# A change to a kernel

A Trainium2 kernel in raw Bass. Each change is traced through the code before it is run; then its result is given, and at the end why.

## The inputs

From the reference program:

~~~python
kernel_name = 'mk_gnn_preln_d2_gnn_r32_5f2463'
~~~

The reference program's inputs, by name, type and shape:

~~~text
x: float32 [3125, 128]
src: int32 [103125]
dst: int32 [103125]
edge_weight: float32 [103125]
L0_gnn_W_S_w: float32 [128, 128]
L0_gnn_W_S_b: float32 [128]
L0_gnn_W_N_w: float32 [128, 128]
L0_gnn_W_N_b: float32 [128]
L1_gnn_Wq: float32 [128, 128]
L1_gnn_bq: float32 [128]
L1_gnn_Wk: float32 [128, 128]
L1_gnn_bk: float32 [128]
L1_gnn_Wv: float32 [128, 128]
L1_gnn_bv: float32 [128]
L1_gnn_Ws: float32 [128, 128]
L1_gnn_bs: float32 [128]
~~~

## The kernel

This version passes the check below. Parts that the changes do not touch are left out, as marked.

~~~python
from contextlib import ExitStack
import numpy as np
import concourse.bass as bass
from concourse import mybir
ALU = mybir.AluOpType
ACT = mybir.ActivationFunctionType
AX = mybir.AxisListType.X
F32 = mybir.dt.float32
BF16 = mybir.dt.bfloat16
I32 = mybir.dt.int32
P = 128
N = 3125
D = 128
E = 103125
NT = -(-N // P)
NP = NT * P
# ... lines 17 to 27 left out
QN = 32
NQ = NP // (2 * QN)
NB = -(-NQ // 4)
NW = 2 * NB
WG = [(0, 4), (4, 6), (10, 6), (16, 6), (22, 4)]
KEYS = 2 * NT
GP = 8
NG = QN // GP
FIELDS = 5
F_KEY, F_LO, F_W = 0, 1, 2
assert sum(n for _, n in WG) == NW and all(n % 2 == 0 for _, n in WG)
# ... lines 39 to 51 stand in the diff
LOOP_FROM, LOOPS = 3, (NT - 4) // RING
LOOP_TO = LOOP_FROM + LOOPS * RING
STEPS = NT + 3
assert sum(n for _, n in SG) == NT and NSG % 2 == 0 and LOOP_TO < NT
TG = [(a, min(4, NT - a)) for a in range(0, NT, 4)]
FD = 640
NF = NP // FD
FH = FD // 2
def build_gnn(nc, x, dst, dst_next, dst_rows, samples, src, edge_weight, ids, consts, slow_iota,
              ws_t, wn_t, wq, wk, wv, wskip, b_s, b_n, bq, bk, bv, b_skip, out):
    outer = ExitStack()
    with outer:
        def sem(name):
            return outer.enter_context(nc.semaphore(name))
        def sb(stack, name, shape, dt=F32):
            return stack.enter_context(nc.sbuf_tensor(name, shape, dt))
        records = nc.dram_tensor("records", (EP + TAIL, REC), BF16).ap()
        gt = nc.dram_tensor("gt", (NT, P, NT, P), F32).ap()
        wt = nc.dram_tensor("wt", (NT, P, NT, P), F32).ap()
        bank = [outer.enter_context(nc.psum_tensor(f"bank{i}", [P, 2, 512], F32)) for i in range(4)]
        def ps(i):
# ... lines 73 to 79 stand in the diff
        bcol = sb(outer, "bcol", [P, 4])
        brow = sb(outer, "brow", [P, 3, D])
        ident = sb(outer, "ident", [P, P])
# ... lines 83 to 85 left out
        rstd = sb(outer, "rstd", [P, NT])
        flag = sb(outer, "flag", [1, 1], I32)
        eps_col = sb(outer, "eps_col", [P, 1])
        WS_, WN_, WQ_, WK_, WV_, WX_ = range(6)
        kt3 = kT[:].rearrange("p (t f) -> p t f", t=NT)
        hT3 = hT[:].rearrange("p (t f) -> p t f", t=NT)
        qt3 = qT[:].rearrange("p (t f) -> p t f", t=NT)
        stage_end = sem("stage_end")
        s_samp, s_dst, s_src, s_w, s_const, s_x, s_wts = (
            sem(n) for n in ("s_samp", "s_dst", "s_src", "s_w", "s_const", "s_x", "s_wts"))
# ... lines 96 to 113 left out
        s_init = sem("s_init")
        s_tab = sem("s_tab")
        s_var = sem("s_var")
        s_std = sem("s_std")
        s_xn = sem("s_xn")
        s_tp = sem("s_tp")
        s_hT = sem("s_hT")
        s_hn = sem("s_hn")
# ... lines 122 to 129 stand in the diff
        s1 = ExitStack()
        win_stack = ExitStack()
        xt = sb(win_stack, "xt", [P, FIELDS, NB * P], BF16)
        lo_tab = sb(win_stack, "lo_tab", [P, P, QN], BF16)
        key_tab = sb(win_stack, "key_tab", [P, KEYS, QN], BF16)
        ctab = sb(s1, "ctab", [P, 2 * P + KEYS])
# ... lines 136 to 165 left out
        s2 = ExitStack()
        oh_lo = sb(s2, "oh_lo", [P, 2, P, QN], BF16)
# ... lines 168 to 173 stand in the diff
        f_src = sb(s2f, "f_src", [P, EC])
# ... lines 175 to 181 left out
        s2f.close()
# ... lines 183 to 210 stand in the diff
        mbc = sb(s4, "mbc", [P, 2, P])
        rden = sb(s4, "rden", [P, 2, 1])
        pre = sb(s4, "pre", [P, 2, D])
# ... lines 214 to 220 stand in the diff
        sub_done, exp_done, p_done, num_ready, rd_ready, pre_ready = (
            sem(n) for n in ("sub_done", "exp_done", "p_done", "num_ready", "rd_ready", "pre_ready"))
        pos_ready, pos_step, elu_exp, out_ready = (sem(n) for n in ("pos_ready", "pos_step", "elu_exp", "out_ready"))
        out_st = [sem("out_st0"), sem("out_st1")]
# ... lines 225 to 230 left out
            return xin[:, :, f, :].rearrange("p b (s e) -> p b s e", s=2)
# ... lines 232 to 237 stand in the diff
            sp.dma_start(ctab[:], consts).then_inc(s_const, 16)
            sp.dma_start(nid[:], ids).then_inc(s_const, 16)
# ... lines 240 to 251 left out
            for i, b in enumerate((b_n, bv, b_skip)):
                sp.dma_start(brow[:, i, :], b.rearrange("(a f) -> a f", a=1).to_broadcast([P, D])).then_inc(s_wts, 16)
            sp.wait_ge(s_rec, 1)
# ... lines 255 to 268 stand in the diff
                sp.dma_start(f_w[:], edge_weight.rearrange("(p c) -> p c", p=P)).then_inc(fs_load, 16)
                sp.dma_start(f_dnum[:], slow_iota).then_inc(fs_load, 16)
                fq = FD // P
                with sp.Fori(0, NF) as c:
                    with sp.Fori(0, NT) as h:
                        sp.wait_ge(fs_ev, (c * NT + h) * 4 + 8)
                        for table, k in ((gt, 0), (wt, 1)):
                            sp.dma_start(
                                table[bass.ds(c * fq, fq), :, bass.ds(h, 1), :].rearrange("b p h n -> p (b h) n"),
# ... lines 278 to 310 stand in the diff
                    rows = min(P, N - t * P)
# ... lines 312 to 319 stand in the diff
                    store_rows(i * RING + k, k % 2)
            for t in range((NT - 5) // RING * RING, NT):
# ... lines 322 to 325 left out
        def _(pool):
            pool.memset(xs[:, NT - 1, :], 0.0).then_inc(s_x0, 1)
            pool.memset(ones[:], 1.0).then_inc(s_init, 1)
# ... lines 329 to 335 stand in the diff
                for k in range(a, a + n):
                    pool.indirect_dma_start(chunk[:, k, :], None, dst_rows,
                                            bass.IndirectOffsetOnAxis(first_i[:, k:k + 1], 0)).then_inc(s_chunk[g], 16)
# ... lines 339 to 346 left out
            end_stage(pool, 1)
# ... lines 348 to 360 stand in the diff
                for a, n in SG:
                    part = sm[:, v, a * P:(a + n) * P].rearrange("p (h d) -> p h d", d=P)
# ... lines 363 to 382 left out
            for t in range(LOOP_TO, STEPS):
                pool_step(t, t % RING, (t - 3) // 2)
        @block.scalar
# ... lines 386 to 392 stand in the diff
            for g, (a, n) in enumerate(WG):
                act.wait_ge(s_chunk[g], 16 * n)
                nc.scalar.copy(chunk_f[:, a:a + n, :], chunk[:, a:a + n, :]).then_inc(s_cast, 1)
# ... lines 396 to 404 left out
            for n, (a, k) in enumerate(TG):
                for t in range(a, a + k):
# ... lines 407 to 417 stand in the diff
                               ps(4 + b % 2).bitcast(BF16)[:, 0:FIELDS * P].rearrange("p (f n) -> p f n", f=FIELDS)
                               ).then_inc(s_xtev, 1)
# ... lines 420 to 425 stand in the diff
                with act.Fori(0, NF) as c:
                    with act.Fori(0, NT) as h:
                        act.wait_ge(fs_mm, c * NT + h + 1)
                        act.wait_ge(fs_free, c * NT + h + 1)
                        for a in range(2):
# ... lines 431 to 479 stand in the diff
                    w, s = (v - 1) % RING, t - 1
                    act.wait_ge(mb_ready, s + 1)
                    act.wait_ge(sub_done, s * NSG + NSG)
# ... lines 483 to 505 left out
        def _(dve):
            steps = [0]
            def step(ins):
                ins.then_inc(v_step, 1)
                steps[0] += 1
                dve.wait_ge(v_step, steps[0])
# ... lines 512 to 515 left out
            for g, (a, n) in enumerate(WG):
# ... lines 517 to 521 left out
                dve.wait_ge(v_step, steps[0])
# ... lines 523 to 529 stand in the diff
            dve.wait_ge(s_src, 16)
            step(V.tensor_scalar(t_i[:], src_i[:], P - 1, None, ALU.bitwise_and))
# ... lines 532 to 540 left out
            def layernorm(k):
                step(V.tensor_reduce(mean[:], xs[:], AX, ALU.add))
                step(V.tensor_scalar(mean[:], mean[:], 1.0 / D, None, ALU.mult))
                step(V.tensor_tensor(kt3, xs[:], mean[:].unsqueeze(2).to_broadcast([P, NT, D]), ALU.subtract))
                step(V.tensor_tensor(qt3, kt3, kt3, ALU.mult))
                V.tensor_reduce(rstd[:], qt3, AX, ALU.add).then_inc(s_var, 1)
                dve.wait_ge(s_std, k)
                step(V.reciprocal(mean[:], rstd[:]))
                V.tensor_tensor(kt3, kt3, mean[:].unsqueeze(2).to_broadcast([P, NT, D]), ALU.mult).then_inc(s_xn, 1)
# ... lines 550 to 564 left out
            dve.wait_ge(s_std, 1)
# ... lines 566 to 573 stand in the diff
                V.tensor_tensor(hv[:, a:a + k, 0:D], ps(2 + n % 2)[:, 0:k * D].rearrange("p (t f) -> p t f", f=D),
                                brow[:, 0:1, :].to_broadcast([P, k, D]), ALU.add).then_inc(s_hnev, 1)
# ... lines 576 to 587 left out
            V.tensor_reduce(badsum[:], bad[:], AX, ALU.add).then_inc(s_bad, 1)
            dve.wait_ge(s_badsum, 1)
            V.tensor_scalar(flag[:], ps(6)[0:1, 0:1], 1.0, None, ALU.min).then_inc(s_flag, 1)
# ... lines 591 to 596 stand in the diff
# ... lines 597 to 604 left out
                with dve.Fori(0, NF):
                    with dve.Fori(0, NT):
                        with dve.Fori(0, EC) as t:
# ... lines 608 to 612 left out
                            V.tensor_scalar(f_od[:, 1, :], f_dnum[:], f_dst[:, bass.ds(t, 1)], f_w[:, bass.ds(t, 1)],
                                            ALU.is_equal, ALU.mult).then_inc(fs_oh, 1)
# ... lines 615 to 654 stand in the diff
                dve.wait_ge(s_ready, t * NSG + g + 1)
                V.tensor_tensor(sm[:, v, a * P:(a + n) * P], score_bank(g)[:, 0:n * P],
# ... lines 657 to 710 left out
            for t in range(LOOP_TO, STEPS):
                dve_step(t, t % RING, t // RING)
# ... lines 713 to 725 stand in the diff
                if n >= 2:
                    pe.wait_ge(s_hT, n - 1)
                for j in range(k):
                    ins = T.transpose(ps(n % 2)[:, j * P:(j + 1) * P], kt3[:, a + j, :], ident[:])
                ins.then_inc(s_tp, 1)
            pe.wait_ge(s_wts, 16 * 12)
            for n, (a, k) in enumerate(TG):
# ... lines 733 to 735 left out
                for j in range(k):
# ... lines 737 to 742 stand in the diff
                    if b >= 2:
                        pe.wait_ge(s_xtev, b - 1)
                    for f in range(FIELDS):
# ... lines 746 to 756 stand in the diff
# ... lines 757 to 764 left out
                with pe.Fori(0, NF) as c:
                    with pe.Fori(0, NT) as h:
                        edge_column(True, c * NT + h)
# ... lines 768 to 842 stand in the diff
                pe.wait_ge(masked, t * NSG + g + 1)
                for j in range(n):
                    ins = T.matmul(score_bank(g)[:, j * P:(j + 1) * P], kT[:, (a + j) * P:(a + j + 1) * P],
                                   qT[:, bass.ds(t * P, P)], start=True, stop=True)
                ins.then_inc(s_ready, 1)
            def values(t, v, g):
                a, n = SG[g]
                pe.wait_ge(p_done, RING * NSG + t * NSG + g + 1)
# ... lines 851 to 857 stand in the diff
            def pe_step(t, v):
                now, before, two = live(t), live(t - 1), live(t - 2)
# ... lines 860 to 930 left out
~~~

## The check

Each version is built for the chip and then run in the instruction-level simulator with its race detector on. The run must end, and the outputs must be finite and agree with the reference within bounds. A version can fail by a data race, a semaphore race, a deadlock, NaN or inf, wrong values, a read of memory that it has not written, or a refusal by the build. The simulator fills memory that was never written with NaN and refuses most reads of bytes that still belong to an earlier tile. The race detector takes semaphore waits and drains, with what follows from them, as order. Queue order serves between TensorE's matmuls and transposes, except in the row-tile case below; on another engine it does not order a compute instruction's write after an earlier compute instruction's read, whatever the distance. It also counts as data races, when nothing orders them, two engines on one PSUM bank and 32-partition quadrant, reads included; two matmuls from different row tiles of one tiling mode into one bank and quadrant; and two Pool instructions in which different Q7 cores both read or both write the same 16 partitions, the cores being counted from each operand's start partition. A wait on an engine's compute instruction covers its earlier compute instructions. Most reads of SBUF or PSUM bytes last written under another tensor's name are refused, padding included.

## Change 1, to the kernel above

~~~diff
--- before.py
+++ after.py
@@ -39,13 +39,14 @@
 assert EC * P == EP and NQ % 2 == 0 and GP * KEYS <= 512 and 2 * SLOTS == P
 BIG = 2.0 ** 100
 SMALL = 2.0 ** 60
+PC = [(a, min(4, NT - a)) for a in range(0, NT, 4)]
+NPC = len(PC)
+SLOTS0 = 2 * NG
+assert NPC < SLOTS0 and NPC % 2 == 1 and NT % 2 == 1
 HC = 5
 NC = NT // HC
 CW = HC * P
-CA = 3 * P
-LB = 5
-NL = NT // LB
-assert NC * HC == NT and NL * LB == NT
+assert NC * HC == NT
 SG = [(0, 7), (7, 6), (13, 6), (19, 6)]
 NSG = len(SG)
 RING = 4
@@ -73,7 +74,7 @@
             return bank[i // 2][:, i % 2, :]
         xs = sb(outer, "xs", [P, NT, D])
         hT = sb(outer, "hT", [P, NP])
-        hv = sb(outer, "hv", [P, NT, D + 1])
+        hv = sb(outer, "hv", [P, NT, D])
         kT = sb(outer, "kT", [P, NP])
         qT = sb(outer, "qT", [P, NP])
         wts = sb(outer, "wts", [P, 6, D])
@@ -122,8 +123,6 @@
         s_hnev = sem("s_hnev")
         s_xt = sem("s_xt")
         s_xtev = sem("s_xtev")
-        s_skip = sem("s_skip")
-        s_skipev = sem("s_skipev")
         def end_stage(eng, k):
             eng.drain().then_inc(stage_end, 1)
             eng.wait_ge(stage_end, 5 * k)
@@ -168,6 +167,8 @@
         oh_key = sb(s2, "oh_key", [P, 2, 4, KEYS, QN], BF16)
         gst = sb(s2, "gst", [P, 2, NT, P])
         wst = sb(s2, "wst", [P, 2, NT, P])
+        wsb = sb(s2, "wsb", [P, 2, 4 * P])
+        hvb = sb(s2, "hvb", [P, 2, D])
         s2.close()
         s2f = ExitStack()
         f_dst = sb(s2f, "f_dst", [P, EC])
@@ -183,28 +184,29 @@
         win_stack.close()
         s_credit = sem("s_credit")
         onehot = sem("onehot")
-        part3 = sem("part3")
+        pool_part = sem("pool_part")
         groups = sem("groups")
         evacs = sem("evacs")
         st = [sem("st0"), sem("st1")]
         fs_load, fs_exp, fs_cvt, fs_num, fs_oh, fs_used, fs_mm, fs_ev, fs_st, fs_free = (
             sem(n) for n in ("fs_load", "fs_exp", "fs_cvt", "fs_num", "fs_oh", "fs_used", "fs_mm", "fs_ev", "fs_st", "fs_free"))
+        s34 = ExitStack()
+        vals = sb(s34, "vals", [P, NT, D + 1])
         s3 = ExitStack()
-        wload = sb(s3, "wload", [P, NL, LB, CW])
-        wsb = sb(s3, "wsb", [P, 5, CW])
+        xn = sb(s3, "xn", [P, 2, HC, D])
+        sq = sb(s3, "sq", [P, HC, D])
+        hc = sb(s3, "hc", [P, CW])
+        ln_c = sb(s3, "ln_c", [P, 3, HC])
         s3.close()
-        wl = [sem(f"wl{k}") for k in range(NL)]
-        turned = sem("turned")
-        wevac_a = sem("wevac_a")
-        wevac_v = sem("wevac_v")
-        l0_mm = sem("l0_mm")
-        agg_ready = sem("agg_ready")
-        agg_out = sem("agg_out")
-        s_r0, s_x1, s_kq, s_kqev, s_v, s_vev, s_qb = (
-            sem(n) for n in ("s_r0", "s_x1", "s_kq", "s_kqev", "s_v", "s_vev", "s_qb"))
+        s3.close()
+        turned, l0_ev, l0_mm, l0_add, hvb_ready, acc_mm, acc_ev = (
+            sem(n) for n in ("turned", "l0_ev", "l0_mm", "l0_add", "hvb_ready", "acc_mm", "acc_ev"))
+        fs_wl = [sem("fs_wl0"), sem("fs_wl1")]
+        r_turned, ln_step, sq_ready, ln_var, ln_std, ln_done, xn_turned, hc_ready = (
+            sem(n) for n in ("r_turned", "ln_step", "sq_ready", "ln_var", "ln_std", "ln_done", "xn_turned", "hc_ready"))
+        k_mm, q_mm, v_mm, skip_mm, proj_a, proj_v, s_qb = (
+            sem(n) for n in ("k_mm", "q_mm", "v_mm", "skip_mm", "proj_a", "proj_v", "s_qb"))
         s4 = ExitStack()
-        gl_sb = sb(s4, "gl_sb", [P, RING, NT * P])
-        sm = sb(s4, "sm", [P, RING, NT * P])
         mx = sb(s4, "mx", [P, P])
         mcol = sb(s4, "mcol", [P, 1])
         diag = sb(s4, "diag", [P, P])
@@ -214,7 +216,10 @@
         pos = sb(s4, "pos", [P, 2, D])
         neg = sb(s4, "neg", [P, 2, D])
         res = sb(s4, "res", [P, 2, D])
+        sm = sb(s4, "sm", [P, RING, NT * P])
+        gl_sb = sb(s4, "gl_sb", [P, RING, NT * P])
         s4.close()
+        s34.close()
         gl = [sem(f"gl{k}") for k in range(RING)]
         s_ready, masked, mx_ready, mt_ready, m_ready, dg_ready, mb_ready, mbc_ready = (
             sem(n) for n in ("s_ready", "masked", "mx_ready", "mt_ready", "m_ready", "dg_ready", "mb_ready", "mbc_ready"))
@@ -232,6 +237,8 @@
         def win_field(cell):
             return win4[:, :, 0:SLOTS, cell].rearrange("p (b s) e -> p b s e", s=2)
         chunk_f = chunk[:].bitcast(F32)
+        def pair(i):
+            return bank[i][:].rearrange("p a b -> p (a b)")
         @block.sync
         def _(sp):
             sp.dma_start(samp_i[:], samples.to_broadcast([P, NCH])).then_inc(s_samp, 16)
@@ -255,14 +262,19 @@
             sp.dma_start(records[0:EP, :].rearrange("(p c) f -> p c f", p=P), rec[:]).then_inc(s_recst, 16)
             sp.dma_start(records[EP:EP + TAIL, :], rpad[:].bitcast(BF16)).then_inc(s_recst, 16)
             sp.wait_ge(s_recst, 32)
-            for s, n in ((groups, 2 * NG), (evacs, 4), (turned, NT), (l0_mm, 5), (masked, 2),
-                         (wevac_a, 1), (wevac_v, 1), (agg_out, 2), (num_ready, RING), (mbc_ready, 1),
-                         (sub_done, 2 * NSG), (p_done, RING * NSG), (pre_ready, 2), (out_ready, 2),
-                         (out_st[0], 16), (out_st[1], 16), (fs_used, 1), (fs_ev, 4), (fs_free, 1)):
+            for s, n in ((groups, 2 * NG), (evacs, 4), (st[0], 16), (st[1], 16), (turned, NPC + 1), (l0_ev, 2),
+                         (l0_mm, 2), (l0_add, NPC + 2), (masked, 2), (num_ready, RING), (mbc_ready, 1), (sub_done, 2 * NSG),
+                         (p_done, RING * NSG), (pre_ready, 2), (out_ready, 2), (out_st[0], 16), (out_st[1], 16),
+                         (fs_used, 1), (fs_ev, 4), (fs_free, 1)):
                 sp.sem_inc(s, n)
             sp.wait_ge(s_flag, 1)
             slow = sp.value_load(flag[0:1, 0:1], min_val=0, max_val=1)
             end_stage(sp, 1)
+            def load_w(t, v):
+                tile = sp.snap(t) if not isinstance(t, int) else t
+                sp.wait_ge(turned, NPC * t + 1)
+                sp.dma_start(wst[:, v, :, :].rearrange("p h n -> p (h n)"),
+                             wt[bass.ds(tile, 1), :, :, :].rearrange("b p h n -> (b p) (h n)")).then_inc(fs_wl[v], 16)
             with sp.If(slow):
                 sp.dma_start(f_i[:, 0, :], dst.rearrange("(p c) -> p c", p=P)).then_inc(fs_load, 16)
                 sp.dma_start(f_i[:, 1, :], src.rearrange("(p c) -> p c", p=P)).then_inc(fs_load, 16)
@@ -278,33 +290,30 @@
                                 f_g[:, k, :].rearrange("p (b n) -> p b n", n=P)).then_inc(fs_st, 16)
                         sp.wait_ge(fs_st, (c * NT + h) * 32 + 32)
                         sp.sem_inc(fs_free, 1)
+                with sp.Fori(0, NT // 2) as i:
+                    load_w(i * 2, 0)
+                    load_w(i * 2 + 1, 1)
+                load_w(NT - 1, 0)
             with sp.Else():
                 def store_tile(i, v):
                     tile = sp.snap(i * 2 + v)
                     sp.wait_ge(evacs, 4 + (i * 2 + v + 1) * (4 * NG))
-                    for table, buf in ((gt, gst), (wt, wst)):
-                        sp.dma_start(table[bass.ds(tile, 1), :, :, :].rearrange("b p h n -> (b p) (h n)"),
-                                     buf[:, v, :, :].rearrange("p h n -> p (h n)")).then_inc(st[v], 16)
+                    sp.dma_start(gt[bass.ds(tile, 1), :, :, :].rearrange("b p h n -> (b p) (h n)"),
+                                 gst[:, v, :, :].rearrange("p h n -> p (h n)")).then_inc(st[v], 16)
                 with sp.Fori(0, NT // 2) as i:
                     store_tile(i, 0)
                     store_tile(i, 1)
                 store_tile(NT // 2, 0)
-                sp.wait_ge(st[0], 32 * (NT // 2 + 1))
-                sp.wait_ge(st[1], 32 * (NT // 2))
+                sp.wait_ge(st[0], 16 + 16 * (NT // 2 + 1))
+                sp.wait_ge(st[1], 16 + 16 * (NT // 2))
             end_stage(sp, 2)
-            with sp.Fori(0, NC) as c:
-                first_tile = sp.snap(c * HC)
-                for k in range(NL):
-                    sp.wait_ge(turned, c * NT + LB * (k + 1))
-                    sp.dma_start(
-                        wload[:, k, :, :],
-                        wt[LB * k:LB * (k + 1), :, bass.ds(first_tile, HC), :].rearrange("b p h n -> p b (h n)"),
-                    ).then_inc(wl[k], 16)
-            end_stage(sp, 3)
             def load_g(t, v):
                 tile = t if isinstance(t, int) else sp.snap(t)
                 sp.wait_ge(p_done, (t + 1) * NSG)
                 sp.dma_start(gl_sb[:, v, :], gt[bass.ds(tile, 1), :, :, :].rearrange("b p h n -> (b p) (h n)")).then_inc(gl[v], 16)
+            for t in range(RING):
+                load_g(t, t)
+            end_stage(sp, 3)
             def store_rows(t, u):
                 sp.wait_ge(out_ready, 2 + t + 1)
                 if isinstance(t, int):
@@ -312,8 +321,7 @@
                     sp.dma_start(out[t * P:t * P + rows, :], res[0:rows, u, :]).then_inc(out_st[u], 16)
                 else:
                     sp.dma_start(out[bass.ds(sp.snap(t * P), P), :], res[:, u, :]).then_inc(out_st[u], 16)
-            for t in range(RING + 1):
-                load_g(t, t % RING)
+            load_g(RING, 0)
             with sp.Fori(0, (NT - 5) // RING) as i:
                 for k in range(RING):
                     load_g(i * RING + k + 5, (k + 5) % RING)
@@ -329,7 +337,6 @@
             pool.memset(rpad[:, 0:1], float(PAD_NODE)).then_inc(s_init, 1)
             pool.memset(rpad[:, 1:REC // 2], 0.0).then_inc(s_init, 1)
             pool.memset(rec32[:, :, 3], 0.0).then_inc(s_init, 1)
-            pool.memset(hv[:, :, D:D + 1], 1.0).then_inc(s_init, 1)
             pool.memset(eps_col[:], EPS).then_inc(s_init, 1)
             for g, (a, n) in enumerate(WG):
                 pool.wait_ge(s_idx, g + 1)
@@ -348,13 +355,18 @@
             with pool.If(slow):
                 pass
             with pool.Else():
-                with pool.Fori(0, NQ // 2) as i:
-                    for u in range(2):
-                        pool.wait_ge(onehot, (i * 2 + u) * 4 + 1)
-                        pool.tensor_tensor(oh_key[:, u, 3, :, :], oh_key[:, u, 0, :, :],
-                                           xt[:, F_W + 2:F_W + 3, bass.ds((i * 2 + u) * QN, QN)].to_broadcast([P, KEYS, QN]),
-                                           ALU.mult).then_inc(part3, 1)
+                def times(t, u, w):
+                    pool.tensor_tensor(oh_key[:, u, 1 + w, :, :], oh_key[:, u, 0, :, :],
+                                       xt[:, F_W + w:F_W + w + 1, bass.ds((t * 2 + u) * QN, QN)].to_broadcast([P, KEYS, QN]),
+                                       ALU.mult).then_inc(pool_part, 1)
+                with pool.Fori(0, NT) as t:
+                    pool.wait_ge(onehot, t * 7 + 1)
+                    times(t, 0, 2)
+                    pool.wait_ge(onehot, t * 7 + 5)
+                    times(t, 1, 2)
+                    times(t, 1, 1)
             end_stage(pool, 2)
+            pool.memset(vals[:, :, D:D + 1], 1.0)
             end_stage(pool, 3)
             def subtract_max(t, v):
                 pool.wait_ge(mbc_ready, 1 + t + 1)
@@ -386,7 +398,10 @@
         def _(act):
             act.wait_ge(s_w, 16)
             nc.scalar.activation(w_in[:], w_in[:], ACT.Exp, scale=-1.0).then_inc(s_ewx, 1)
-            act.wait_ge(s_init, 6)
+            act.wait_ge(s_const, 32)
+            nc.scalar.copy(lo_tab[:], ctab[:, 0:P].unsqueeze(2).to_broadcast([P, P, QN])).then_inc(s_tab, 1)
+            nc.scalar.copy(key_tab[:], ctab[:, 2 * P:2 * P + KEYS].unsqueeze(2).to_broadcast([P, KEYS, QN])).then_inc(s_tab, 1)
+            act.wait_ge(s_init, 5)
             act.wait_ge(s_x, 32)
             for t in range(NT):
                 nc.scalar.activation(kt3[:, t, :], xs[:, t, :], ACT.Identity, accum_out=nmean[:, t:t + 1]).then_inc(s_sum, 1)
@@ -407,11 +422,16 @@
                     ins = nc.scalar.activation(kt3[:, t, :], xs[:, t, :], ACT.Relu, bias=nmean[:, t:t + 1],
                                                scale=mean[:, t:t + 1])
                 ins.then_inc(s_xn, 1)
-            def relu_turned(first_count):
+            def copy_turned():
                 for n, (a, k) in enumerate(TG):
-                    act.wait_ge(s_tp, first_count + n + 1)
-                    nc.scalar.activation(hT[:, a * P:(a + k) * P], ps(n % 2)[:, 0:k * P], ACT.Relu).then_inc(s_hT, 1)
-            relu_turned(0)
+                    act.wait_ge(s_tp, n + 1)
+                    nc.scalar.copy(hT[:, a * P:(a + k) * P], ps(n % 2)[:, 0:k * P]).then_inc(s_hT, 1)
+            copy_turned()
+            act.wait_ge(s_wts, 16 * 12)
+            for j, (a, k) in enumerate(PC):
+                act.wait_ge(acc_mm, j + 1)
+                nc.scalar.activation(kT[:, a * P:(a + k) * P], ps(6 + j % 2)[:, 0:k * P], ACT.Identity,
+                                     bias=bcol[:, 0:1]).then_inc(acc_ev, 1)
             for b in range(NB):
                 act.wait_ge(s_xt, b + 1)
                 nc.scalar.copy(xt[:, :, b * P:(b + 1) * P],
@@ -420,6 +440,15 @@
             act.wait_ge(s_flag, 1)
             slow = act.value_load(flag[0:1, 0:1], min_val=0, max_val=1)
             end_stage(act, 1)
+            def act_hv(s, w):
+                act.wait_ge(l0_mm, NPC * s + 1)
+                nc.scalar.copy(hvb[:, w, :], hv[:, bass.ds(s, 1), :].rearrange("p t f -> p (t f)")).then_inc(hvb_ready, 1)
+            def act_piece(s, w, j):
+                n = PC[j][1] * P
+                at = (w + j) % 2
+                act.wait_ge(turned, NPC + 1 + NPC * s + j + 1)
+                act.wait_ge(l0_mm, NPC * s + j + 1)
+                nc.scalar.copy(wsb[:, at, 0:n], ps(4 + at)[:, 0:n]).then_inc(l0_ev, 1)
             with act.If(slow):
                 act.wait_ge(fs_load, 64)
                 nc.scalar.activation(f_w[:], f_w[:], ACT.Exp, scale=-1.0).then_inc(fs_exp, 1)
@@ -431,49 +460,66 @@
                             nc.scalar.activation(f_g[:, 0, a * FH:(a + 1) * FH], ps(a)[:, 0:FH], ACT.Identity,
                                                  bias=-SMALL, scale=BIG).then_inc(fs_ev, 1)
                             nc.scalar.copy(f_g[:, 1, a * FH:(a + 1) * FH], ps(2 + a)[:, 0:FH]).then_inc(fs_ev, 1)
+                def act_turn(s, w):
+                    act_hv(s, w)
+                    for j in range(NPC):
+                        act_piece(s, w, j)
+                with act.Fori(0, NT // 2) as i:
+                    act_turn(i * 2, 0)
+                    act_turn(i * 2 + 1, 1)
+                act_turn(NT - 1, 0)
             with act.Else():
-                def evacuate(i, v):
-                    if not (isinstance(i, int) and i == 0):
-                        act.wait_ge(st[v], i * 32)
-                    for u in range(2):
-                        for g in range(NG):
-                            act.wait_ge(groups, 2 * NG + ((i * 2 + v) * 2 + u) * NG + g + 1)
-                            def place(buf):
-                                half = buf[:, v, :, u * 2 * QN:(u + 1) * 2 * QN].rearrange("p h (s n) -> p n s h", s=2)
-                                return half[:, g * GP:(g + 1) * GP, :, :]
-                            def pairs(i):
-                                return ps(i)[:, 0:GP * KEYS].rearrange("p (j s h) -> p j s h", j=GP, s=2)
-                            nc.scalar.activation(place(gst), pairs(g % 2), ACT.Identity, bias=-SMALL,
-                                                 scale=BIG).then_inc(evacs, 1)
-                            nc.scalar.copy(place(wst), pairs(2 + g % 2)).then_inc(evacs, 1)
-                evacuate(0, 0)
-                evacuate(0, 1)
-                with act.Fori(1, NT // 2) as i:
-                    evacuate(i, 0)
-                    evacuate(i, 1)
-                evacuate(NT // 2, 0)
+                def evacuate(t, v, uses, j):
+                    u, g = j // NG, j % NG
+                    if j == 0:
+                        act.wait_ge(st[v], uses * 16 + 16)
+                        act.wait_ge(turned, NPC * t + 1)
+                    act.wait_ge(groups, 2 * NG + t * SLOTS0 + j + 1)
+                    def place(buf):
+                        half = buf[:, v, :, u * 2 * QN:(u + 1) * 2 * QN].rearrange("p h (s n) -> p n s h", s=2)
+                        return half[:, g * GP:(g + 1) * GP, :, :]
+                    def pairs(i):
+                        return ps(i)[:, 0:GP * KEYS].rearrange("p (j s h) -> p j s h", j=GP, s=2)
+                    nc.scalar.activation(place(gst), pairs(g % 2), ACT.Identity, bias=-SMALL, scale=BIG).then_inc(evacs, 1)
+                    nc.scalar.copy(place(wst), pairs(2 + g % 2)).then_inc(evacs, 1)
+                def act_tile(t, v, uses, before):
+                    for j in range(SLOTS0):
+                        evacuate(t, v, uses, j)
+                        if before and j == 0:
+                            act_hv(t - 1, 1 - v)
+                        if before and j < NPC:
+                            act_piece(t - 1, 1 - v, j)
+                act_tile(0, 0, 0, False)
+                with act.Fori(0, NT // 2) as i:
+                    act_tile(i * 2 + 1, 1, i, True)
+                    act_tile(i * 2 + 2, 0, i + 1, True)
+                act_hv(NT - 1, 0)
+                for j in range(NPC):
+                    act_piece(NT - 1, 0, j)
             end_stage(act, 2)
-            with act.Fori(0, NC) as c:
-                for b in range(NT):
-                    act.wait_ge(turned, NT + c * NT + b + 1)
-                    act.wait_ge(l0_mm, c * NT + b + 1)
-                    nc.scalar.copy(wsb[:, b % 5, CA:CW], ps(2 * (b % 2) + 1)[:, 0:CW - CA]).then_inc(wevac_a, 1)
-                act.wait_ge(agg_ready, c + 1)
-                nc.scalar.activation(kT[:, bass.ds(c * CW, CA)], ps(4)[:, 0:CA], ACT.Relu,
-                                     bias=bcol[:, 0:1]).then_inc(agg_out, 1)
-                nc.scalar.activation(kT[:, bass.ds(c * CW + CA, CW - CA)], ps(5)[:, 0:CW - CA], ACT.Relu,
-                                     bias=bcol[:, 0:1]).then_inc(agg_out, 1)
-            act.wait_ge(s_var, 1)
-            nc.scalar.activation(rstd[:], rstd[:], ACT.Sqrt, bias=eps_col[:, 0:1], scale=1.0 / D).then_inc(s_std, 1)
-            relu_turned(len(TG))
+            def act_square(d):
+                act.wait_ge(ln_step, d * 4 + 4)
+                nc.scalar.activation(sq[:], xn[:, d % 2, :, :], ACT.Square).then_inc(sq_ready, 1)
+            def act_root(d):
+                act.wait_ge(ln_var, d + 1)
+                nc.scalar.activation(ln_c[:, 1, :], ln_c[:, 1, :], ACT.Sqrt, bias=eps_col[:, 0:1],
+                                     scale=1.0 / D).then_inc(ln_std, 1)
+            act_square(0)
+            act_root(0)
             act.wait_ge(s_qb, 1)
-            for n, (a, k) in enumerate(TG):
-                act.wait_ge(s_kq, 2 * n + 1)
-                nc.scalar.activation(kT[:, a * P:(a + k) * P], ps(2)[:, 0:k * P], ACT.Identity,
-                                     bias=bcol[:, 2:3]).then_inc(s_kqev, 1)
-                act.wait_ge(s_kq, 2 * n + 2)
-                nc.scalar.activation(qT[:, a * P:(a + k) * P], ps(3)[:, 0:k * P], ACT.Identity,
-                                     bias=bcol[:, 3:4], scale=float(D) ** -0.5).then_inc(s_kqev, 1)
+            for d in range(NC):
+                cols = slice(d * CW, (d + 1) * CW)
+                act.wait_ge(xn_turned, d + 1)
+                nc.scalar.activation(hc[:], pair(1)[:, 0:CW], ACT.Relu).then_inc(hc_ready, 1)
+                if d + 1 < NC:
+                    act_square(d + 1)
+                act.wait_ge(k_mm, d + 1)
+                nc.scalar.activation(kT[:, cols], pair(2)[:, 0:CW], ACT.Identity, bias=bcol[:, 2:3]).then_inc(proj_a, 1)
+                if d + 1 < NC:
+                    act_root(d + 1)
+                act.wait_ge(q_mm, d + 1)
+                nc.scalar.activation(qT[:, cols], pair(2)[:, 0:CW], ACT.Identity, bias=bcol[:, 3:4],
+                                     scale=float(D) ** -0.5).then_inc(proj_a, 1)
             end_stage(act, 3)
             def act_step(t, v):
                 if live(t - 1):
@@ -523,7 +569,7 @@
                 step(V.tensor_scalar(first[:, a:a + n], cnt[:, a:a + n], -1.0, 0.0, ALU.add, ALU.max))
                 V.tensor_copy(first_i[:, a:a + n], first[:, a:a + n]).then_inc(s_idx, 1)
             dve.wait_ge(s_dst, 32)
-            dve.wait_ge(s_init, 6)
+            dve.wait_ge(s_init, 5)
             step(V.tensor_copy(rec32[:, :, 0], dst_i[:]))
             step(V.tensor_tensor(t_f[:], dstn_i[:], dst_i[:], ALU.is_lt))
             step(V.tensor_reduce(bad[:, 0:1], t_f[:], AX, ALU.add))
@@ -566,8 +612,6 @@
             V.reciprocal(mean[:], rstd[:]).then_inc(s_ln, 1)
             dve.wait_ge(s_ln, 2)
             V.tensor_tensor(nmean[:], nmean[:], mean[:], ALU.mult).then_inc(s_ln, 1)
-            V.tensor_copy(lo_tab[:], ctab[:, 0:P].unsqueeze(2).to_broadcast([P, P, QN])).then_inc(s_tab, 1)
-            V.tensor_copy(key_tab[:], ctab[:, 2 * P:2 * P + KEYS].unsqueeze(2).to_broadcast([P, KEYS, QN])).then_inc(s_tab, 1)
             dve.wait_ge(s_wts, 16 * 12)
             for n, (a, k) in enumerate(TG):
                 dve.wait_ge(s_hn, n + 1)
@@ -591,6 +635,13 @@
             dve.wait_ge(s_flag, 1)
             slow = dve.value_load(flag[0:1, 0:1], min_val=0, max_val=1)
             end_stage(dve, 1)
+            def dve_piece(s, w, j):
+                a, n = PC[j]
+                at = (w + j) % 2
+                dve.wait_ge(l0_mm, 2 + NPC * s + j + 1)
+                dve.wait_ge(l0_add, NPC * s + j + 3)
+                cols = slice(a * P, (a + n) * P)
+                V.tensor_tensor(kT[:, cols], kT[:, cols], ps(6 + at)[:, 0:n * P], ALU.add).then_inc(l0_add, 1)
             with dve.If(slow):
                 dve.wait_ge(fs_load, 64)
                 V.tensor_copy(f_dst[:], f_i[:, 0, :]).then_inc(fs_cvt, 1)
@@ -615,40 +666,86 @@
                         next_numbers(f_snum, P)
                     next_numbers(f_snum, -NP)
                     next_numbers(f_dnum, FD)
+                with dve.Fori(0, NT // 2) as i:
+                    for w in range(2):
+                        for j in range(NPC):
+                            dve_piece(i * 2 + w, w, j)
+                for j in range(NPC):
+                    dve_piece(NT - 1, 0, j)
             with dve.Else():
-                with dve.Fori(0, NQ // 2) as i:
-                    for u in range(2):
-                        q = i * 2 + u
-                        dve.wait_ge(groups, (q + 1) * NG)
-                        def along(f, n):
-                            return xt[:, f:f + 1, bass.ds(q * QN, QN)].to_broadcast([P, n, QN])
-                        V.tensor_tensor(oh_key[:, u, 0, :, :], along(F_KEY, KEYS), key_tab[:], ALU.is_equal).then_inc(onehot, 1)
-                        V.tensor_tensor(oh_lo[:, u, :, :], along(F_LO, P), lo_tab[:], ALU.is_equal).then_inc(onehot, 1)
-                        dve.wait_ge(onehot, q * 4 + 1)
-                        for w in range(2):
-                            V.tensor_tensor(oh_key[:, u, 1 + w, :, :], oh_key[:, u, 0, :, :], along(F_W + w, KEYS),
-                                            ALU.mult).then_inc(onehot, 1)
+                def quad(t, u, pieces):
+                    q = t * 2 + u
+                    dve.wait_ge(groups, (q + 1) * NG)
+                    def along(f, n):
+                        return xt[:, f:f + 1, bass.ds(q * QN, QN)].to_broadcast([P, n, QN])
+                    V.tensor_tensor(oh_key[:, u, 0, :, :], along(F_KEY, KEYS), key_tab[:], ALU.is_equal).then_inc(onehot, 1)
+                    V.tensor_tensor(oh_lo[:, u, :, :], along(F_LO, P), lo_tab[:], ALU.is_equal).then_inc(onehot, 1)
+                    if pieces:
+                        dve_piece(*pieces[0])
+                    dve.wait_ge(onehot, t * 7 + u * 4 + 1)
+                    for w in range(2 - u):
+                        V.tensor_tensor(oh_key[:, u, 1 + w, :, :], oh_key[:, u, 0, :, :], along(F_W + w, KEYS),
+                                        ALU.mult).then_inc(onehot, 1)
+                    for piece in pieces[1:]:
+                        dve_piece(*piece)
+                def dve_tile(t, v, before, two_before):
+                    quad(t, 0, [(t - 2, v, j) for j in range(3, NPC)] if two_before else [])
+                    quad(t, 1, [(t - 1, 1 - v, j) for j in range(3)] if before else [])
+                dve.wait_ge(s_tab, 2)
+                dve_tile(0, 0, False, False)
+                dve_tile(1, 1, True, False)
+                with dve.Fori(1, NT // 2) as i:
+                    dve_tile(i * 2, 0, True, True)
+                    dve_tile(i * 2 + 1, 1, True, True)
+                dve_tile(NT - 1, 0, True, True)
+                for j in range(3, NPC):
+                    dve_piece(NT - 2, 1, j)
+                for j in range(NPC):
+                    dve_piece(NT - 1, 0, j)
             end_stage(dve, 2)
-            with dve.Fori(0, NC) as c:
-                for b in range(NT):
-                    dve.wait_ge(turned, NT + c * NT + b + 1)
-                    dve.wait_ge(l0_mm, c * NT + b + 1)
-                    V.tensor_copy(wsb[:, b % 5, 0:CA], ps(2 * (b % 2))[:, 0:CA]).then_inc(wevac_v, 1)
-            for n, (a, k) in enumerate(TG):
-                dve.wait_ge(s_r0, n + 1)
-                V.tensor_tensor(xs[:, a:a + k, :], xs[:, a:a + k, :],
-                                ps(6 + n % 2)[:, 0:k * D].rearrange("p (t f) -> p t f", f=D), ALU.add).then_inc(s_x1, 1)
-            dve.wait_ge(s_x1, len(TG))
-            step(V.tensor_scalar(bcol[:, 3:4], bcol[:, 1:2], float(D) ** -0.5, None, ALU.mult))
-            layernorm(2)
+            mean_c, var_c, inv_c = (ln_c[:, r, :] for r in range(3))
+            def tiles(d):
+                return slice(d * HC, (d + 1) * HC)
+            def along_row(col):
+                return col.unsqueeze(2).to_broadcast([P, HC, D])
+            def rows_in(i):
+                return pair(i)[:, 0:CW].rearrange("p (t f) -> p t f", f=D)
+            def centre(d):
+                flat = xs[:, tiles(d), :].rearrange("p t f -> p (t f)")
+                dve.wait_ge(r_turned, d + 1)
+                V.scalar_tensor_tensor(out=flat, in0=pair(0)[:, 0:CW], scalar=0.0, in1=flat, op0=ALU.max,
+                                       op1=ALU.add).then_inc(ln_step, 1)
+                dve.wait_ge(ln_step, d * 4 + 1)
+                V.tensor_reduce(mean_c, xs[:, tiles(d), :], AX, ALU.add).then_inc(ln_step, 1)
+                dve.wait_ge(ln_step, d * 4 + 2)
+                V.tensor_scalar(mean_c, mean_c, 1.0 / D, None, ALU.mult).then_inc(ln_step, 1)
+                dve.wait_ge(ln_step, d * 4 + 3)
+                V.tensor_tensor(xn[:, d % 2, :, :], xs[:, tiles(d), :], along_row(mean_c), ALU.subtract).then_inc(ln_step, 1)
+            def variance(d):
+                dve.wait_ge(sq_ready, d + 1)
+                V.tensor_reduce(var_c, sq[:], AX, ALU.add).then_inc(ln_var, 1)
+            def normalise(d):
+                dve.wait_ge(ln_std, d + 1)
+                V.reciprocal(inv_c, var_c).then_inc(ln_done, 1)
+                dve.wait_ge(ln_done, d * 2 + 1)
+                V.tensor_tensor(xn[:, d % 2, :, :], xn[:, d % 2, :, :], along_row(inv_c), ALU.mult).then_inc(ln_done, 1)
             V.tensor_scalar(bcol[:, 3:4], bcol[:, 1:2], float(D) ** -0.5, None, ALU.mult).then_inc(s_qb, 1)
-            for n, (a, k) in enumerate(TG):
-                dve.wait_ge(s_v, n + 1)
-                V.tensor_tensor(hv[:, a:a + k, 0:D], ps(4 + n % 2)[:, 0:k * D].rearrange("p (t f) -> p t f", f=D),
-                                brow[:, 1:2, :].to_broadcast([P, k, D]), ALU.add).then_inc(s_vev, 1)
-                dve.wait_ge(s_skip, n + 1)
-                V.tensor_tensor(hT3[:, a:a + k, :], ps(6 + n % 2)[:, 0:k * D].rearrange("p (t f) -> p t f", f=D),
-                                brow[:, 2:3, :].to_broadcast([P, k, D]), ALU.add).then_inc(s_skipev, 1)
+            centre(0)
+            variance(0)
+            normalise(0)
+            for d in range(NC):
+                if d + 1 < NC:
+                    centre(d + 1)
+                dve.wait_ge(v_mm, d + 1)
+                V.tensor_tensor(vals[:, tiles(d), 0:D], rows_in(3), brow[:, 1:2, :].to_broadcast([P, HC, D]),
+                                ALU.add).then_inc(proj_v, 1)
+                if d + 1 < NC:
+                    variance(d + 1)
+                dve.wait_ge(skip_mm, d + 1)
+                V.tensor_tensor(hT3[:, tiles(d), :], rows_in(3), brow[:, 2:3, :].to_broadcast([P, HC, D]),
+                                ALU.add).then_inc(proj_v, 1)
+                if d + 1 < NC:
+                    normalise(d + 1)
             end_stage(dve, 3)
             def mask(t, v, g):
                 a, n = SG[g]
@@ -713,13 +810,6 @@
         @block.tensor
         def _(pe):
             T = nc.tensor
-            def turn_rows(first_count, src3, done, banks, free):
-                for n, (a, k) in enumerate(TG):
-                    if n >= 2:
-                        pe.wait_ge(free, first_count + n - 1)
-                    for j in range(k):
-                        ins = T.transpose(ps(banks + n % 2)[:, j * P:(j + 1) * P], src3[:, a + j, :], ident[:])
-                    ins.then_inc(done, 1)
             pe.wait_ge(s_id, 2)
             for n, (a, k) in enumerate(TG):
                 pe.wait_ge(s_xn, n + 1)
@@ -737,6 +827,11 @@
                     ins = T.matmul(ps(2 + n % 2)[:, j * D:(j + 1) * D], hT[:, (a + j) * P:(a + j + 1) * P], wts[:, WN_, :],
                                    start=True, stop=True)
                 ins.then_inc(s_hn, 1)
+            for j, (a, k) in enumerate(PC):
+                if j >= 2:
+                    pe.wait_ge(acc_ev, j - 1)
+                T.matmul(ps(6 + j % 2)[:, 0:k * P], wts[:, WS_, :], hT[:, a * P:(a + k) * P], start=True,
+                         stop=True).then_inc(acc_mm, 1)
             for g, (a, n) in enumerate(WG):
                 pe.wait_ge(s_xin, (g + 1) * FIELDS)
                 for b in range(a // 2, (a + n) // 2):
@@ -746,11 +841,27 @@
                         ins = T.transpose(ps(4 + b % 2).bitcast(BF16)[:, f * P:(f + 1) * P], xin[:, b, f, :], ident_b[:])
                     ins.then_inc(s_xt, 1)
             pe.wait_ge(s_bad, 1)
-            pe.wait_ge(s_init, 6)
+            pe.wait_ge(acc_ev, NPC)
+            pe.wait_ge(s_init, 5)
             T.matmul(ps(6)[0:1, 0:1], badsum[:], ones[:, 0:1], start=True, stop=True).then_inc(s_badsum, 1)
             pe.wait_ge(s_flag, 1)
             slow = pe.value_load(flag[0:1, 0:1], min_val=0, max_val=1)
             end_stage(pe, 1)
+            def pe_turn(s, w, j):
+                a, n = PC[j]
+                at = (w + j) % 2
+                pe.wait_ge(l0_ev, NPC * s + j + 1)
+                for h in range(n):
+                    ins = T.transpose(ps(4 + at)[:, h * P:(h + 1) * P], wst[:, w, a + h, :], ident[:])
+                ins.then_inc(turned, 1)
+            def pe_product(s, w, j):
+                n = PC[j][1] * P
+                at = (w + j) % 2
+                if j == 0:
+                    pe.wait_ge(hvb_ready, s + 1)
+                pe.wait_ge(l0_ev, 2 + NPC * s + j + 1)
+                pe.wait_ge(l0_add, NPC + NPC * s + j + 1)
+                T.matmul(ps(6 + at)[:, 0:n], hvb[:, w, :], wsb[:, at, 0:n], start=True, stop=True).then_inc(l0_mm, 1)
             with pe.If(slow):
                 def edge_column(first, tiles_before=None):
                     pe.wait_ge(fs_oh, 3)
@@ -768,75 +879,85 @@
                         with pe.Fori(1, EC):
                             edge_column(False)
                         pe.drain().then_inc(fs_mm, 1)
+                def pe_tile_slow(s, w, uses):
+                    pe.wait_ge(fs_wl[w], uses * 16 + 16)
+                    for j in range(NPC + 1):
+                        if j < NPC:
+                            pe_turn(s, w, j)
+                        if j >= 1:
+                            pe_product(s, w, j - 1)
+                with pe.Fori(0, NT // 2) as i:
+                    pe_tile_slow(i * 2, 0, i)
+                    pe_tile_slow(i * 2 + 1, 1, i)
+                pe_tile_slow(NT - 1, 0, NT // 2)
             with pe.Else():
-                with pe.Fori(0, NQ // 2) as i:
-                    for u in range(2):
-                        q = i * 2 + u
-                        pe.wait_ge(onehot, q * 4 + 4)
-                        pe.wait_ge(part3, q + 1)
-                        for g in range(NG):
-                            pe.wait_ge(evacs, (q * NG + g) * 2 + 2)
-                            for j in range(GP):
-                                p = g * GP + j
-                                lo = oh_lo[:, u, :, p]
-                                for w in range(3):
-                                    T.matmul(ps(2 + g % 2)[:, j * KEYS:(j + 1) * KEYS], lo, oh_key[:, u, 1 + w, :, p],
-                                             start=w == 0, stop=w == 2)
-                                ins = T.matmul(ps(g % 2)[:, j * KEYS:(j + 1) * KEYS], lo, oh_key[:, u, 0, :, p],
-                                               start=True, stop=True)
-                            ins.then_inc(groups, 1)
+                def pe_group(t, j):
+                    u, g = j // NG, j % NG
+                    if g == 0:
+                        pe.wait_ge(onehot, t * 7 + 4 + 3 * u)
+                        pe.wait_ge(pool_part, t * 3 + 1 + 2 * u)
+                    pe.wait_ge(evacs, (t * SLOTS0 + j) * 2 + 2)
+                    for n in range(GP):
+                        p = g * GP + n
+                        lo = oh_lo[:, u, :, p]
+                        for w in range(3):
+                            T.matmul(ps(2 + g % 2)[:, n * KEYS:(n + 1) * KEYS], lo, oh_key[:, u, 1 + w, :, p],
+                                     start=w == 0, stop=w == 2)
+                        ins = T.matmul(ps(g % 2)[:, n * KEYS:(n + 1) * KEYS], lo, oh_key[:, u, 0, :, p],
+                                       start=True, stop=True)
+                    ins.then_inc(groups, 1)
+                def pe_layer0(s, w, j):
+                    if j == 0:
+                        pe.wait_ge(evacs, 4 + (s + 1) * 2 * SLOTS0)
+                    if j < NPC:
+                        pe_turn(s, w, j)
+                    if j >= 1:
+                        pe_product(s, w, j - 1)
+                def pe_tile(t, v, before):
+                    for j in range(SLOTS0):
+                        pe_group(t, j)
+                        if before:
+                            pe_layer0(t - 1, 1 - v, j)
+                pe_tile(0, 0, False)
+                with pe.Fori(0, NT // 2) as i:
+                    pe_tile(i * 2 + 1, 1, True)
+                    pe_tile(i * 2 + 2, 0, True)
+                for j in range(SLOTS0):
+                    pe_layer0(NT - 1, 0, j)
             end_stage(pe, 2)
-            with pe.Fori(0, NC) as c:
-                def turn(b):
-                    k = b // LB
-                    if b % LB == 0:
-                        pe.wait_ge(wl[k], c * 16 + 16)
-                    for s in (wevac_a, wevac_v):
-                        pe.wait_ge(s, c * NT + max(b, 1))
-                    for h in range(HC):
-                        to = ps(2 * (b % 2))[:, h * P:(h + 1) * P] if h < 3 else ps(2 * (b % 2) + 1)[:, (h - 3) * P:(h - 2) * P]
-                        ins = T.transpose(to, wload[:, k, b % LB, h * P:(h + 1) * P], ident[:])
-                    ins.then_inc(turned, 1)
-                def product(b):
-                    for s in (wevac_a, wevac_v):
-                        pe.wait_ge(s, 1 + c * NT + b + 1)
-                    T.matmul(ps(4)[:, 0:CA], hv[:, b, 0:D], wsb[:, b % 5, 0:CA], start=b == 0, stop=False)
-                    T.matmul(ps(5)[:, 0:CW - CA], hv[:, b, 0:D], wsb[:, b % 5, CA:CW], start=b == 0,
-                             stop=False).then_inc(l0_mm, 1)
-                turn(0)
-                for b in range(NT):
-                    if b + 1 < NT:
-                        turn(b + 1)
-                    if b == 0:
-                        pe.wait_ge(agg_out, c * 2 + 2)
-                    product(b)
-                T.matmul(ps(4)[:, 0:CA], wts[:, WS_, :], hT[:, bass.ds(c * CW, CA)], start=False, stop=True)
-                T.matmul(ps(5)[:, 0:CW - CA], wts[:, WS_, :], hT[:, bass.ds(c * CW + CA, CW - CA)], start=False,
-                         stop=True).then_inc(agg_ready, 1)
-            pe.wait_ge(agg_out, 2 + 2 * NC)
-            turn_rows(0, kt3, s_r0, 6, s_x1)
-            pe.wait_ge(s_xn, len(TG) + 1)
-            turn_rows(len(TG), kt3, s_tp, 0, s_hT)
-            pe.wait_ge(s_hT, 2 * len(TG))
-            for n, (a, k) in enumerate(TG):
-                if n >= 1:
-                    pe.wait_ge(s_kqev, 2 * n - 1)
-                T.matmul(ps(2)[:, 0:k * P], wts[:, WK_, :], hT[:, a * P:(a + k) * P], start=True, stop=True).then_inc(s_kq, 1)
-                if n >= 1:
-                    pe.wait_ge(s_kqev, 2 * n)
-                T.matmul(ps(3)[:, 0:k * P], wts[:, WQ_, :], hT[:, a * P:(a + k) * P], start=True, stop=True).then_inc(s_kq, 1)
-                if n >= 2:
-                    pe.wait_ge(s_vev, n - 1)
-                for j in range(k):
-                    ins = T.matmul(ps(4 + n % 2)[:, j * D:(j + 1) * D], hT[:, (a + j) * P:(a + j + 1) * P], wts[:, WV_, :],
-                                   start=True, stop=True)
-                ins.then_inc(s_v, 1)
-                if n >= 2:
-                    pe.wait_ge(s_skipev, n - 1)
-                for j in range(k):
-                    ins = T.matmul(ps(6 + n % 2)[:, j * D:(j + 1) * D], hT[:, (a + j) * P:(a + j + 1) * P], wts[:, WX_, :],
-                                   start=True, stop=True)
-                ins.then_inc(s_skip, 1)
+            def turn_sums(d):
+                if d >= 1:
+                    pe.wait_ge(ln_step, d * 4 - 3)
+                for j in range(HC):
+                    a = (d * HC + j) * P
+                    ins = T.transpose(pair(0)[:, j * P:(j + 1) * P], kT[:, a:a + P], ident[:])
+                ins.then_inc(r_turned, 1)
+            def across(i, w, done):
+                for a, n in ((0, 4 * P), (4 * P, CW - 4 * P)):
+                    ins = T.matmul(pair(i)[:, a:a + n], wts[:, w, :], hc[:, a:a + n], start=True, stop=True)
+                ins.then_inc(done, 1)
+            def down(i, w, done):
+                for j in range(HC):
+                    ins = T.matmul(pair(i)[:, j * D:(j + 1) * D], hc[:, j * P:(j + 1) * P], wts[:, w, :], start=True, stop=True)
+                ins.then_inc(done, 1)
+            turn_sums(0)
+            for d in range(NC):
+                if d + 1 < NC:
+                    turn_sums(d + 1)
+                pe.wait_ge(ln_done, d * 2 + 2)
+                for j in range(HC):
+                    ins = T.transpose(pair(1)[:, j * P:(j + 1) * P], xn[:, d % 2, j, :], ident[:])
+                ins.then_inc(xn_turned, 1)
+                pe.wait_ge(hc_ready, d + 1)
+                if d >= 1:
+                    pe.wait_ge(proj_a, d * 2)
+                    pe.wait_ge(proj_v, d * 2)
+                across(2, WK_, k_mm)
+                down(3, WV_, v_mm)
+                pe.wait_ge(proj_a, d * 2 + 1)
+                across(2, WQ_, q_mm)
+                pe.wait_ge(proj_v, d * 2 + 1)
+                down(3, WX_, skip_mm)
             end_stage(pe, 3)
             def scores(t, g):
                 a, n = SG[g]
@@ -851,7 +972,7 @@
                 if g == 0:
                     pe.wait_ge(pre_ready, t + 1)
                 for h in range(a, a + n):
-                    ins = T.matmul(ps(4 + v % 2)[:, 0:D + 1], sm[:, v, h * P:(h + 1) * P], hv[:, h, :], start=h == 0,
+                    ins = T.matmul(ps(4 + v % 2)[:, 0:D + 1], sm[:, v, h * P:(h + 1) * P], vals[:, h, :], start=h == 0,
                                    stop=h == NT - 1)
                 if g == NSG - 1:
                     ins.then_inc(num_ready, 1)
~~~

### Trace

1. Inventory, in diff order.
- Constants: PC (7 pieces: six of 4 tiles, one of 1), NPC=7, SLOTS0=8. With NT=25, the assert 7<8, odd, odd holds.
- `hv` loses its ones column; `vals` in s34 takes it.
- s2 gains `wsb`, `hvb`; s3 now holds `xn`, `sq`, `hc`, `ln_c`; in s4 `sm` and `gl_sb` move last; many semaphores are swapped.
- SP: new prefills, `load_w` (slow branch), no `wt` store in the fast branch, four `load_g` moved into stage 3.
- Pool: one memset dropped, new `times`, memset of `vals`.
- ACT: tables moved here, `copy_turned`, self term into kT, stage 2 pieces, stage 3 pipeline.
- DVE: `dve_piece`, `quad`, chunked layer norm. PE: the matching halves, banks 4-7 in stage 2, pairs 0-3 in stage 3.

2. Space. Stage 2: five 12,800 B tensors, wts and small ones give about 70 KB; xt 16,640 + lo_tab 8,192 + key_tab 3,200; s2 is 16,384 + 25,600 + 25,600 + 25,600 + 4,096 + 1,024 = 98,304. About 197 KB against roughly 213 KB. Stage 4: 70 KB + 12,900 + 102,400 + about 6 KB is smaller. A second `s3.close()` on an emptied stack does nothing.

3. Early `load_g`. Could gl_sb, written during stage 3, land on xn, sq or hc? s3 takes 5,120+2,560+2,560+60 = 10,300 B; in s4, `sm` (51,200 B) lies ahead of gl_sb from the same base, so gl_sb is beyond. p_done is prefilled 16, so t=0..3 (4..16) go through. `gt` is complete: `sp.wait_ge(st[0], 16 + 16 * (NT // 2 + 1))` and its twin precede.

4. Stage 1. s_init now counts ones, two rpad, rec32, eps = 5, matching all three waits. ACT's tables wait `s_const, 32`; DVE has `dve.wait_ge(s_tab, 2)`. Second Relu dropped: kt3 is already Relu'd, so a plain copy agrees.
The self term overwrites kT, which PE transposed from: `acc_mm` follows those transposes on PE, and a wait covers earlier ones. Banks 6/7: j=2 waits acc_ev 1, so piece 0 is out; the badsum matmul into bank 6 waits `acc_ev, NPC`. ACT and PE both run transposes, acc, then xt, so no cycle. Lines 550-564 of DVE are left out; whether they touch kT cannot be seen.

5. One-hot counts. DVE adds 4 for u=0 and 3 for u=1, seven per tile; PE waits 7t+4 and 7t+7. Pool waits 7t+1 and 7t+5, exactly the two key writes, and adds 3; PE waits 3t+1, 3t+3. Slots: u=0 DVE writes 1,2 and Pool 3; u=1 DVE writes 1, Pool 3,2. Rewriting waits `groups (q+1)*NG` with prefill 8: q=2 needs 12, quad 0 finished, and PE had waited for Pool, so Pool's reads are covered too.

6. Piece counters, m=7s+j, at=m%2 because NPC is odd.
- turn m needs l0_ev m+1, prefill 2: m=2 needs evacuation 0. Bank 4+at is free.
- ACT needs turned 8+m+1, its own turn, and l0_mm m+1, product m-2, freeing wsb.
- product needs l0_ev m+3, l0_add 8+m with prefill 9: m=2 needs add 0. Bank 6+at is free.
- DVE needs l0_mm m+3, and l0_add m+3: m=7 needs 10, add 0, the same kT columns.
- wst reuse: tile 2 waits turned 15 = 8+7, tile 0 fully turned. hvb: s=2 waits l0_mm 15, product 12, beyond tile 0's last (6).
- gst: uses=1 waits 32, the first store landed; one store per semaphore is in flight.

7. Does the interleaving close a cycle? PE in tile t, slot j: group j, turn j, product j-1 of tile t-1. ACT: evac j, then piece j. Product j-1 needs piece j-1, which needs turn j-1 and product j-3: earlier. `act_hv(s)` needs product 7s-2, tile s-1's j=5, issued in PE tile s slot 6: earlier than tile s+1.
DVE, tile t=5: quad(5,0) waits tile 4's u=0 groups, then adds (3,3), waiting product 3 in PE tile 4 slot 4; that slot needs quad(4,1), already issued. Product 5 in slot 6 needs add (3,3); product 6 in slot 7 needs add (3,4), after quad(5,0)'s multiplies, which wait only for their key. quad(5,1) piece (4,0) needs PE tile 5 slot 1, which needs only quad(5,0). No cycle.
Ends: t=0 has none, t=1 takes (0,0..2), t=24 takes (22,3..6), (23,0..2); the tail takes (23,3..6), (24,0..6). PE and ACT tails do tile 24.

8. Value of layer 0. Old sum: over n of hv[n,b,f]·w[b,p,h,n] into column hP+p. New: transpose of wst[:,w,a+h,:] gives [n,p], times hvb=hv of tile s, added to kT columns of piece a. Same sum, bias and self term seeded, Relu later by `scalar=0.0 ... op0=ALU.max`.

9. Slow branch. load_w for t=2 waits turned 15; fs_wl is separate per buffer. The `wt` writes are waited by fs_st. Some f_* lines are left out, so their exact extents are not added up.

10. Stage 3, PE/ACT/DVE. Iteration d: turn_sums(d+1) waits ln_step 4d+1, centre(d)'s read of pair 0. Transposes to pair 1 wait ln_done 2d+2; the earlier hc_ready freed pair 1. K waits proj_a 2d and V proj_v 2d; Q and skip wait 2d+1. ACT root(d+1) needs variance(d+1), after V's evacuation, and V is issued without waiting for Q: no cycle. hc is rewritten after xn_turned d+2, past all of PE's reads in iteration d. kT columns d are overwritten after k_mm, later than turn_sums(d).

11. DVE write-after-read, where queue order is no help. mean_c: centre(d+1) waits 4(d+1)+1, covering the subtract at 4d+4. inv_c: that same wait covers multiply d before reciprocal d+1. var_c: reciprocal d is waited by ln_done 2d+1. xn[d%2]: r_turned d+1 follows PE's reads of xn(d-2). sq: ACT's square(d+1) waits a DVE step after variance(d).

12. Legality. `scalar_tensor_tensor` has one PSUM input, the other SBUF. Matmuls are split 512+128, inside banks; the fifth transpose starts bank two. Pool touches no PSUM. `vals[:, :, D:D+1]` is memset beside DVE's 0:D columns without a wait: disjoint bytes, and end_stage 3 precedes reads.

13. No fault found. Riskiest is kT accumulated in place by DVE beside the slot pipeline; `dve.wait_ge(l0_add, NPC * s + j + 3)` closes it. Remaining doubt lies in the left-out lines. The forecast is a pass.

Verdict before the run: it passes the check (chance of passing: 83 in 100).

### Result

The version passed the check.

## Why change 1 passed

A near version deadlocked:

~~~text
DeadlockException: Deadlock detected!
simulate(): machine quiescent with 53 timeline(s) still parked — deadlock:
  core 0 I-1446: parked on SemWait { wait: SyncWait { sync_type: semaphore, id: 196, ant_name: Some("mb_ready"), wait_mode: sem_ge_imm, wait_value: Some(1), wait_reg: None }, receive_overhead_ns: 4 }
  core 0 I-241: parked on SemWait { wait: SyncWait { sync_type: semaphore, id: 200, ant_name: Some("p_done"), wait_mode: sem_ge_imm, wait_value: Some(20), wait_reg: None }, receive_overhead_ns: 0 }
[cut]
~~~

From that version to this one:

~~~diff
--- before.py
+++ after.py
@@ -264,5 +264,5 @@
             sp.wait_ge(s_recst, 32)
             for s, n in ((groups, 2 * NG), (evacs, 4), (st[0], 16), (st[1], 16), (turned, NPC + 1), (l0_ev, 2),
-                         (l0_mm, 2), (l0_add, NPC + 2), (num_ready, RING), (mbc_ready, 1), (sub_done, 2 * NSG),
+                         (l0_mm, 2), (l0_add, NPC + 2), (masked, 2), (num_ready, RING), (mbc_ready, 1), (sub_done, 2 * NSG),
                          (p_done, RING * NSG), (pre_ready, 2), (out_ready, 2), (out_st[0], 16), (out_st[1], 16),
                          (fs_used, 1), (fs_ev, 4), (fs_free, 1)):
~~~

Every prefill whose semaphore is still waited on had to keep an entry in the rewrite of SP's list, including those for stage 4, whose waits the change does not edit. The line that matters is `(l0_mm, 2), (l0_add, NPC + 2), (masked, 2), ...`, which keeps the entry of the earlier passing kernel.

PE's `scores` begins with `pe.wait_ge(masked, t * NSG + g + 1)`. For t=0, g=0 and g=1 that asks for 1 and 2, which the prefill supplies. From g=2 on, each wait needs the mask two groups back.

The near version lacks only this entry. PE then waits for masked 1 before the first scores. DVE's mask waits `s_ready, t * NSG + g + 1`, that is 1, which only those scores raise. Neither can start.

The message shows victims downstream: `mb_ready` at 1 (ACT's wait for tile s=0) and `p_done` at 20. The latter is SP's `load_g(RING, 0)`, (4+1)*4, against a prefill of 16. The PE and DVE waits are not among the two entries printed, and the rest of the message is cut; mask's increment of `masked` is not printed. The rule comes from the code: a wait for a consumer's release that is made at the first uses too needs the credits that those first uses ask for.

On a chip. No chip run of this version is shown, and a pass in the simulator leaves that open.

The trace in hindsight. The forecast was right, and steps 6, 7 and 10 carry it: their credits for `turned`, `l0_ev`, `l0_mm`, `l0_add`, the interleaving and the stage 3 order recount correctly. 

The gap is `masked`: step 1 says only "new prefills", and step 3 tests `p_done` alone among the stage 4 credits, so the entry that the near version lost was never compared with `scores`. The reasons therefore reach the verdict without this risk.

Step 4 leaves DVE lines that are not printed, and step 9 the slow branch's extents. The pass settles step 4 for the simulator. Whether the slow branch ran is not shown, so its waits stay unproved by this result.

To carry over. When a change rewrites a list of semaphore prefills, match each entry against the first wait on that semaphore in every stage, unedited ones too: a producer that waits for its consumer's release even at its first uses needs initial credits or both wait for ever.
